# A change to a kernel

A Trainium2 kernel in Tile. Each change is traced through the code before it is run; then its result is given, and at the end why.

## The reference

~~~python
import numpy as np
import jax
import jax.numpy as jnp
def _softmax(x, axis=-1):
    return jax.nn.softmax(x, axis=axis)
def _gelu(x):
    return jax.nn.gelu(x, approximate=True)
def _silu(x):
    return jax.nn.silu(x)
def _sigmoid(x):
    return jax.nn.sigmoid(x)
def _layernorm(x, axis=-1, eps=1e-05):
    m = jnp.mean(x, axis=axis, keepdims=True)
    v = jnp.var(x, axis=axis, keepdims=True)
    return (x - m) / jnp.sqrt(v + eps)
def _scatter_add(tgt, idx, src, axis=0):
    return tgt.at[idx].add(src)
def _segment_sum(src, seg, n):
    return jax.ops.segment_sum(src, seg, n)
kernel_name = 'mk_adaln_ffn_d1_seqx_r4_637a3e'
def setup_inputs(seed: int=0):
    np.random.seed(seed)
    _w = jnp.asarray
    def _rec_inputs():
        import jax
        import jax.numpy as jnp
        _rk = jax.random.key(seed)
        x = -0.000125 + 0.9999 * jax.random.normal(jax.random.fold_in(_rk, 1), (32, 64, 256), jnp.float32)
        _lenS = 64 - jax.random.randint(jax.random.fold_in(_rk, 7), (32,), 0, max(1, 64 // 4) + 1, jnp.int32)
        _lenS2 = 64 - jax.random.randint(jax.random.fold_in(_rk, 8), (32,), 0, max(1, 64 // 4) + 1, jnp.int32)
        cond_1024 = jax.random.uniform(jax.random.fold_in(_rk, 11), (32, 256), jnp.float32, 0.0, 0.999927)
        return (x, cond_1024)
    x, cond_1024 = _rec_inputs()
    def _L0_cond_setup():
        import jax, jax.numpy as jnp
        import numpy as np
        DT = 0.001
        key = jax.random.key(seed)
        k1, k2 = jax.random.split(key)
        inputs = jax.random.normal(k1, (16, 512, 256), dtype=jnp.float32)
        initial_state = jax.random.uniform(k2, (16, 256), dtype=jnp.float32)
        return {'inputs': inputs, 'initial_state': initial_state}
    _L0_cond_all = _L0_cond_setup()
    _L0_cond_in = {k: v for k, v in _L0_cond_all.items() if k in ()}
    del _L0_cond_all
    def _L0_ffn_setup():
        import jax, jax.numpy as jnp
        import numpy as np
        HID, FFN, E, K = (256, 1024, 8, 2)
        CAP_FACTOR = 1.25
        key = jax.random.key(seed)
        k1, k2, k3, k4 = jax.random.split(key, 4)
        B, T = (4, 512)
        x = jax.random.normal(k1, (B, T, HID), dtype=jnp.float32)
        router_w = jax.random.normal(k2, (E, HID), dtype=jnp.float32) * 0.02
        w1 = jax.random.normal(k3, (E, HID, FFN), dtype=jnp.float32) * 0.02
        w2 = jax.random.normal(k4, (E, FFN, HID), dtype=jnp.float32) * 0.02
        return {'x': x, 'router_w': router_w, 'w1': w1, 'w2': w2}
    _L0_ffn_all = _L0_ffn_setup()
    _L0_ffn_in = {k: v for k, v in _L0_ffn_all.items() if k in ('router_w', 'w1', 'w2')}
    del _L0_ffn_all
    return {'x': x, 'cond_1024': cond_1024, 'L0_ffn_router_w': _L0_ffn_in['router_w'], 'L0_ffn_w1': _L0_ffn_in['w1'], 'L0_ffn_w2': _L0_ffn_in['w2']}
def reference(x, cond_1024, L0_ffn_router_w, L0_ffn_w1, L0_ffn_w2):
    import jax
    import jax.numpy as jnp
    def _L0_cond_ref(inputs, initial_state):
        import jax, jax.numpy as jnp
        import numpy as np
        DT = 0.001
        rates = jax.nn.relu(inputs) * DT
        c = initial_state[:, None, :] + jnp.cumsum(rates, axis=1)
        fl = jnp.floor(c)
        prev = jnp.concatenate([jnp.floor(initial_state)[:, None, :], fl[:, :-1, :]], axis=1)
        spikes = fl - prev
        return spikes / DT
    def _L0_ffn_ref(x, router_w, w1, w2):
        import jax, jax.numpy as jnp
        import numpy as np
        HID, FFN, E, K = (256, 1024, 8, 2)
        CAP_FACTOR = 1.25
        B, T, H = x.shape
        N = B * T
        x_flat = x.reshape(N, H)
        C = max(1, int(CAP_FACTOR * N / E * K))
        logits = x_flat @ router_w.T
        probs = jax.nn.softmax(logits, axis=-1)
        top_v, top_i = jax.lax.top_k(probs, K)
        top_v = top_v / jnp.sum(top_v, axis=-1, keepdims=True)
        out = jnp.zeros_like(x_flat)
        for k in range(K):
            eid = top_i[:, k]
            gate = top_v[:, k]
            onehot = jax.nn.one_hot(eid, E, dtype=jnp.int32)
            pos = jnp.take_along_axis(jnp.cumsum(onehot, axis=0), eid[:, None], axis=1)[:, 0] - 1
            keep = pos < C
            slot = jnp.where(keep, eid * C + pos, E * C)
            buf = jnp.zeros((E * C + 1, H), dtype=x.dtype).at[slot].add(x_flat * keep[:, None].astype(x.dtype))
            expert_in = buf[:E * C].reshape(E, C, H)
            h = jax.nn.gelu(jnp.einsum('ech,ehf->ecf', expert_in, w1), approximate=False)
            y = jnp.einsum('ecf,efh->ech', h, w2)
            tok = y.reshape(E * C, H)[jnp.minimum(slot, E * C - 1)]
            out = out + tok * (gate * keep.astype(x.dtype))[:, None]
        return out.reshape(B, T, H)
    x = x + _L0_ffn_ref(_L0_cond_ref(x, cond_1024), L0_ffn_router_w, L0_ffn_w1, L0_ffn_w2)
    return x
_drawn_inputs = setup_inputs
def setup_inputs(seed=0):
    import zlib
    import numpy as np
    out = dict(_drawn_inputs(seed))
    spreads = {}
    factors = {}
    for name, (base, spread) in spreads.items():
        noise = np.random.default_rng([zlib.crc32(name.encode()), seed]).standard_normal(out[name].shape)
        drawn = base * np.exp(spread * noise) if base else spread * noise
        out[name] = jnp.asarray(drawn.astype(out[name].dtype))
    for name, factor in factors.items():
        out[name] = (out[name] * factor).astype(out[name].dtype)
    return out
~~~

## The kernel

This version passes the check below. Parts that the changes do not touch are left out, as marked.

~~~python
from contextlib import ExitStack
import concourse.bass as bass
import concourse.tile as tile
from concourse import mybir
from concourse._compat import with_exitstack
from concourse.masks import make_identity, make_upper_triangular
F32 = mybir.dt.float32
BF16 = mybir.dt.bfloat16
I32 = mybir.dt.int32
U32 = mybir.dt.uint32
AF = mybir.ActivationFunctionType
ALU = mybir.AluOpType
AX = mybir.AxisListType
PSUM = bass.MemoryType.PSUM
DT = 0.001
# ... lines 16 to 21 left out
def adaln_ffn_kernel(
    ctx: ExitStack,
    tc: tile.TileContext,
    x: bass.AP,
    cond: bass.AP,
    router_w: bass.AP,
    w1: bass.AP,
    w2: bass.AP,
    out: bass.AP,
):
    nc = tc.nc
    P = 128
    B, T, H = x.shape
    E, _, FF = w1.shape
    N = B * T
    NB = N // P
    HC = H // P
    FC = FF // P
    WE = HC * FF
    assert WE == FC * H
    GB = 4
    xf = x.rearrange("b t h -> (b t) h")
    of = out.rearrange("b t h -> (b t) h")
    const = ctx.enter_context(tc.tile_pool(name="const", bufs=1))
    wpool = ctx.enter_context(tc.tile_pool(name="weights", bufs=1))
    dram = ctx.enter_context(tc.tile_pool(name="dram", bufs=1, space=bass.MemoryType.DRAM))
    cond_sb = const.tile([B, H], F32, name="cond_sb")
    nc.scalar.dma_start(cond_sb, cond)
    x_sb = const.tile([P, NB, H], F32, name="x_sb")
    for g in range(NB // GB):
        s = slice(g * GB, (g + 1) * GB)
        nc.sync.dma_start(x_sb[:, s, :], xf.rearrange("(i p) h -> p i h", p=P)[:, s, :])
    rw_sb = const.tile([E, H], F32, name="rw_sb")
    nc.scalar.dma_start(rw_sb, router_w)
    w2_sb = wpool.tile([P, E * WE], F32, name="w2_sb")
    for e in range(E):
        nc.sync.dma_start(
            w2_sb[:, e * WE : (e + 1) * WE].rearrange("p (c h) -> p c h", c=FC),
            w2[e].rearrange("(c p) h -> p c h", p=P),
        )
    for g in range(NB // GB):
        s = slice(g * GB, (g + 1) * GB)
        nc.sync.dma_start(of.rearrange("(i p) h -> p i h", p=P)[:, s, :], x_sb[:, s, :])
    spk_dram = dram.tile([N, H], F32, name="spk_dram")
    y_dram = dram.tile([tiles_at_most(N, E, 2) * P, H], F32, name="y_dram")
    shape = (B, T, H, E, FF)
    bad_i = const.tile([P, 1], I32, name="bad_i")
    sparse(tc, x_sb, cond_sb, rw_sb, w1.rearrange("e h f -> (e h) f"), w2_sb, of, bad_i, shape)
    bad = nc.values_load(
# ... lines 71 to 73 left out
        skip_runtime_bounds_check_because="it is a count of flags, at most 16 in a partition",
    )
    with tc.If(bad > 0):
        general(tc, x_sb, cond_sb, rw_sb, w1, w2_sb, out, spk_dram, y_dram, shape)
SB = 32
RE = 64
@with_exitstack
def sparse(ctx, tc, x_sb, cond_sb, rw_sb, w1r, w2_sb, of, bad_i, shape):
    nc = tc.nc
    P = 128
    B, T, H, E, FF = shape
    K = 2
    N = B * T
    NB = N // P
    HC = H // P
    FC = FF // P
    WE = HC * FF
    CAP = max(1, int(CAP_FACTOR * N / E * K))
    JT = NB * SB // P
    BT = NB // JT
    U = E // 2
    FAR = 4096.0
    assert E * H <= FAR
    sc = ctx.enter_context(tc.tile_pool(name="sc", bufs=1))
# ... lines 98 to 103 stand in the diff
        nc.gpsimd.memset(trib[j * T : (j + 1) * T, (j + 1) * T :], 0.0)
    selc = sc.tile([3 * B, B], BF16, name="selc")
    selt = sc.tile([3 * B, B, T], BF16, name="selt")
    nc.gpsimd.memset(selc, 0.0)
    def diagonal(ap, base, value):
        nc.gpsimd.affine_select(
# ... lines 110 to 113 left out
            base=base,
            pattern=[[-1, ap.shape[1]]],
            channel_multiplier=1,
# ... lines 117 to 119 left out
    for q in range(4):
        s = slice(q * B // 4, (q + 1) * B // 4)
        nc.vector.tensor_copy(selt[:, s, :], selc[:, s].unsqueeze(2).to_broadcast([3 * B, B // 4, T]))
    ident = sc.tile([P, P], F32, name="ident")
    make_identity(nc, ident)
    dm = sc.tile([P, P], BF16, name="dm")
    dmt = sc.tile([P, P], BF16, name="dmt")
    nc.gpsimd.memset(dm, 0.0)
    nc.gpsimd.memset(dmt, 0.0)
    for j in range(P // T):
        s = slice(j * T, (j + 1) * T)
        diagonal(dm[s, s], 0, 1.0)
        diagonal(dm[s, s], 1, -1.0)
        diagonal(dmt[s, s], 0, 1.0)
        diagonal(dmt[s, s], -1, -1.0)
    tri = sc.tile([P, P], BF16, name="tri")
    make_upper_triangular(nc, tri)
    ones = sc.tile([P, P], BF16, name="ones")
    nc.gpsimd.memset(ones, 1.0)
    def iota(out, pattern, base=0, channel_multiplier=0):
        nc.gpsimd.iota(
            out,
            pattern=pattern,
            base=base,
# ... lines 144 to 158 stand in the diff
        nc.gpsimd.memset(half[d * RE : (d + 1) * RE, d : d + 1], 1.0)
    w1_row = sc.tile([P, U], F32, name="w1_row")
    for d in range(2):
        iota(w1_row[d * RE : (d + 1) * RE, :], [[2 * H, U]], base=d * H + int(FAR))
    cols = sc.tile([P, HC, 4], BF16, name="cols")
    hid = sc.tile([P, HC], I32, name="hid")
    nc.gpsimd.iota(hid, pattern=[[P, HC]], base=0, channel_multiplier=1)
    nc.gpsimd.memset(cols[:, :, 0], 1.0)
    nc.gpsimd.tensor_copy(cols[:, :, 1], hid)
    hsq = sc.tile([P, HC], I32, name="hsq")
    nc.gpsimd.tensor_tensor(hsq, hid, hid, ALU.mult)
    nc.vector.tensor_scalar(hid, hsq, 8, None, ALU.logical_shift_right)
# ... lines 171 to 181 stand in the diff
    idx_s = sc.tile([P, U], U32, name="idx_s")
    def pieces(out3, of, tmp):
        nc.vector.tensor_copy(out3[0], of)
        nc.vector.tensor_tensor(tmp, of, out3[0], ALU.subtract)
        nc.vector.tensor_copy(out3[1], tmp)
        nc.vector.tensor_tensor(tmp, tmp, out3[1], ALU.subtract)
# ... lines 188 to 217 stand in the diff
                        selt[:, i * nb : (i + 1) * nb, :].rearrange("p b t -> p (b t)"),
                        con,
                        start=False,
                        stop=True,
                    )
                for v in range(2):
                    i = 4 * g + 2 * w + v
# ... lines 225 to 230 stand in the diff
        rwc = big.tile([P, HC, C], BF16, name="rwc")
        tp = small("rwt_ps", HC * E).rearrange("p (c e) -> p c e", e=E)
        for c in range(HC):
            nc.tensor.transpose(tp[:, c, :], rw_sb[:, c * P : (c + 1) * P], ident[:E, :E])
        nc.vector.tensor_scalar(rwt, tp, INV_DT, None, ALU.mult)
        pieces([rwc[:, :, c * E : (c + 1) * E] for c in range(3)], rwt, rtmp)
        nc.vector.tensor_copy(rwc[:, :, 3 * E :], cols)
        df = small("df", NB)
        nc.tensor.matmul(df, dm, sums, start=True, stop=True)
        live = big.tile([P, NB], BF16, name="live")
        nc.vector.tensor_scalar(live, df, 0.0, None, ALU.not_equal)
        rank = small("rank", NB)
# ... lines 243 to 275 stand in the diff
        for j in range(JT):
# ... lines 277 to 283 stand in the diff
                )
        tok_ps = small("tok_ps", JT)
# ... lines 286 to 316 stand in the diff
                cum_ps[:, k].rearrange("p j e -> p (j e)"),
                tri,
                oh[:, k].rearrange("p j e -> p (j e)"),
                start=True,
                stop=False,
            )
            for j in range(JT - 1):
                nc.tensor.matmul(
                    cum_ps[:, k, j + 1 :, :],
                    ones,
                    oh[:, k, j, :].unsqueeze(1).to_broadcast([P, JT - 1 - j, E]),
# ... lines 328 to 330 left out
            if k == 1:
                for j in range(JT):
                    nc.tensor.matmul(
                        cum_ps[:, k],
                        ones,
                        oh[:, 0, j, :].unsqueeze(1).to_broadcast([P, JT, E]),
# ... lines 337 to 339 left out
        info = big.tile([P, JT, 6], BF16, name="info")
        dec = big.tile([P, 2, JT], F32, name="dec")
        sums_h = big.tile([P, JT, 4], F32, name="sums_h")
        nc.vector.tensor_copy(sums_h, lg_ps[:, :, 3 * E :])
# ... lines 344 to 346 left out
        nc.vector.scalar_tensor_tensor(dec[:, 0], dec[:, 0], 2.0, dec[:, 1], ALU.mult, ALU.subtract)
        nc.vector.tensor_scalar(dec[:, 0], dec[:, 0], 0.0, None, ALU.max)
        root = nc.scalar.activation(dec[:, 0], dec[:, 0], AF.Sqrt)
        nc.vector.tensor_tensor(info[:, :, 0], dec[:, 0], s1c, ALU.add)
        nc.vector.scalar_tensor_tensor(info[:, :, 1], s1c, 2.0, info[:, :, 0], ALU.mult, ALU.subtract)
        nc.gpsimd.memset(info[:, :, 2], 1.0)
        nc.vector.tensor_scalar(info[:, :, 3], sums_h[:, :, 0], 1.5, None, ALU.is_ge)
# ... lines 354 to 392 stand in the diff
                nc.gpsimd.indirect_dma_start(
# ... lines 394 to 408 stand in the diff
        nc.vector.tensor_tensor(g1, g1, g0, ALU.mult)
        before = big.tile([P, JT], F32, name="before")
        tok = big.tile([P, JT], F32, name="tok")
        nc.vector.scalar_tensor_tensor(tok, blk, float(P), tok_ps, ALU.mult, ALU.add)
        nc.vector.tensor_reduce(before, cum_ps[:, 0], AX.X, ALU.add)
        nc.vector.scalar_tensor_tensor(before, tok, 1.0, before, ALU.add, ALU.subtract)
        t0_ps = small("t0_ps", E)
        for j in range(JT):
            nc.tensor.matmul(t0_ps, ones, oh[:, 0, j, :], start=(j == 0), stop=(j == JT - 1))
# ... lines 418 to 420 left out
        nc.vector.tensor_tensor(pos[:, 1, :], pos[:, 1, :], t0_ps[:, 1:2].to_broadcast([P, JT]), ALU.subtract)
        g = big.tile([P, K, JT, E], F32, name="g")
        for k, gk in enumerate((g0, g1)):
            nc.vector.tensor_tensor(g[:, k], oh[:, k], bc(gk, E), ALU.mult)
            nc.vector.scalar_tensor_tensor(
                g[:, k, :, k], pos[:, k, :], float(CAP), g[:, k, :, k], ALU.is_le, ALU.mult
# ... lines 427 to 429 left out
        gpc = big.tile([P, JT, E, 3], BF16, name="gpc")
        pieces([gpc[:, :, :, c] for c in range(3)], gsum, g[:, 0])
        gr_ps = small("gr_ps", U * 6).rearrange("p (u d c) -> p u d c", d=2, c=3)
        for u in range(U):
# ... lines 434 to 440 stand in the diff
                )
        gd = big.tile([P, U, 2], F32, name="gd")
        nc.vector.tensor_reduce(gd, gr_ps, AX.X, ALU.add)
        nc.vector.tensor_scalar(gd[:, :, 0], gd[:, :, 0], half[:, 0:1], None, ALU.mult)
        nc.vector.scalar_tensor_tensor(gate, gd[:, :, 1], half[:, 1:2], gd[:, :, 0], ALU.mult, ALU.add)
# ... lines 446 to 453 stand in the diff
    with ExitStack() as s2:
        fw = s2.enter_context(tc.tile_pool(name="fw", bufs=2))
        ps_ht = s2.enter_context(tc.tile_pool(name="ps_ht", bufs=3, space=PSUM))
        ps_e = s2.enter_context(tc.tile_pool(name="ps_e", bufs=1, space=PSUM))
        ps_y = s2.enter_context(tc.tile_pool(name="ps_y", bufs=2, space=PSUM))
        def first(u):
            h = fw.tile([P, FF], F32, name="h")
            ht = fw.tile([P, FC, P], F32, name="ht")
            for f in range(FF // 512):
                s = slice(f * 512, (f + 1) * 512)
                nc.vector.tensor_tensor(w1g[:, u, 0, s], w1g[:, u, 0, s], w1g[:, u, 1, s], ALU.add)
                nc.scalar.activation(h[:, s], w1g[:, u, 0, s], AF.Gelu, scale=INV_DT)
                ht_ps = ps_ht.tile([P, 4, P], F32, name="ht_ps")
                for q in range(4):
                    nc.tensor.transpose(ht_ps[:, q, :], h[:, (4 * f + q) * P : (4 * f + q + 1) * P], ident)
# ... lines 469 to 484 stand in the diff
                        y_ps[d * RE : (d + 1) * RE, :],
                        ht[:, q, d * RE : (d + 1) * RE],
                        w2_sb[:, w : w + H],
# ... lines 488 to 493 stand in the diff
        def give(u, y):
            o_ps = ps_y.tile([P, H], F32, name="o_ps")
            nc.tensor.matmul(o_ps, same[:, u, :], y, start=True, stop=True)
            o = fw.tile([P, H], F32, name="o")
            nc.vector.tensor_scalar(o, o_ps, use[:, u : u + 1], None, ALU.mult)
            nc.gpsimd.indirect_dma_start(
                out=of,
                out_offset=bass.IndirectOffsetOnAxis(ap=idx_s[:, u : u + 1], axis=0),
                in_=o,
# ... lines 503 to 509 stand in the diff
        twice = big.tile([P, U], F32, name="twice")
        nc.vector.tensor_reduce(twice, same[:, :, :RE], AX.X, ALU.add)
        nc.vector.tensor_scalar(twice, twice, half[:, 1:2], None, ALU.mult)
        nc.vector.tensor_tensor(use, ri[:, :, 2], twice, ALU.subtract)
# ... lines 514 to 516 left out
        nc.tensor.matmul(dr_ps, tri, dead, start=True, stop=True)
        drk = big.tile([P, 2], BF16, name="drk")
        nc.vector.tensor_tensor(drk, dr_ps, dead, ALU.mult)
        dsel = big.tile([P, 2, RE], BF16, name="dsel")
# ... lines 521 to 527 stand in the diff
        nc.tensor.matmul(dt_ps, dsel.rearrange("p d r -> p (d r)"), place, start=True, stop=True)
        dtok = big.tile([P, 1], F32, name="dtok")
        nc.vector.scalar_tensor_tensor(dtok, half[:, 1:2], float(P), dt_ps, ALU.mult, ALU.add)
        rtok = big.tile([P, U], F32, name="rtok")
        nc.vector.scalar_tensor_tensor(rtok, ri[:, :, 5], float(P), ri[:, :, 4], ALU.mult, ALU.add)
        nc.vector.tensor_scalar(rtok, rtok, dtok, None, ALU.subtract)
# ... lines 534 to 537 left out
        worst = big.tile([P, 8], F32, name="worst")
        def check(n, op, value, col, parts=P):
            nc.vector.tensor_scalar(
                flag[:parts, n : n + 1], worst[:parts, col : col + 1], value, None, op
            )
        nc.vector.tensor_reduce(worst[:B, 0:1], cond_sb, AX.X, ALU.max)
        nc.vector.tensor_reduce(worst[:B, 1:2], cond_sb, AX.X, ALU.min)
        check(0, ALU.is_ge, 1.0, 0, B)
        check(1, ALU.is_lt, 0.0, 1, B)
        nc.vector.tensor_reduce(worst[:, 3:4], rk, AX.X, ALU.max)
        check(3, ALU.is_gt, float(SB), 3)
        nc.vector.tensor_reduce(worst[:, 4:5], sums_h[:, :, 0], AX.X, ALU.max)
        check(4, ALU.is_gt, 2.5, 4)
        nc.vector.tensor_reduce(worst[:, 5:6], row2, AX.XYZ, ALU.max)
# ... lines 552 to 576 stand in the diff
        nc.vector.tensor_reduce(nbad, bad_ps, AX.X, ALU.add)
        nc.vector.tensor_copy(bad_i, nbad)
@with_exitstack
def general(ctx, tc, x_sb, cond_sb, rw_sb, w1, w2_sb, out, spk_dram, y_dram, shape):
    nc = tc.nc
    P = 128
    B, T, H, E, FF = shape
    K = 2
    N = B * T
    NB = N // P
    HC = H // P
    FC = FF // P
    WE = HC * FF
    CAP = max(1, int(CAP_FACTOR * N / E * K))
    NT = tiles_at_most(N, E, K)
    MAXT = -(-min(K * CAP, N) // P)
    GB = 4
    NG = NB // GB
    BG = GB * P // T
    of = out.rearrange("b t h -> (b t) h").rearrange("(i p) h -> p i h", p=P)
    gc = ctx.enter_context(tc.tile_pool(name="gc", bufs=1))
    w1_sb = gc.tile([P, E * WE], F32, name="w1_sb")
    for e in range(E):
        nc.sync.dma_start(
            w1_sb[:, e * WE : (e + 1) * WE].rearrange("p (c f) -> p c f", c=HC),
# ... lines 602 to 605 left out
    tri = gc.tile([P, P], F32, name="tri")
    make_upper_triangular(nc, tri)
    trib = gc.tile([P, P], F32, name="trib")
    make_upper_triangular(nc, trib)
    for j in range(P // T - 1):
        nc.gpsimd.memset(trib[j * T : (j + 1) * T, (j + 1) * T :], 0.0)
    ones = gc.tile([P, P], F32, name="ones")
    nc.gpsimd.memset(ones, 1.0)
    def iota_f(name, shape, pattern, base=0, channel_multiplier=0):
        t_i = gc.tile(shape, I32, name=name + "_i")
        nc.gpsimd.iota(t_i, pattern=pattern, base=base, channel_multiplier=channel_multiplier)
# ... lines 617 to 622 left out
    tok_id = iota_f("tok_id", [P, NB], [[P, NB]], channel_multiplier=1)
    rev_e = iota_f("rev_e", [P, E], [[-1, E]], base=E)
    slot_u = gc.tile([P, K, NB], U32, name="slot_u")
    gate = gc.tile([P, K, NB], F32, name="gate")
    idx_u = gc.tile([P, NT], U32, name="idx_u")
    off_i = gc.tile([P, NT], I32, name="off_i")
    with ExitStack() as s1:
        big = s1.enter_context(tc.tile_pool(name="big", bufs=1))
        work = s1.enter_context(tc.tile_pool(name="work", bufs=2))
        ps_c = s1.enter_context(tc.tile_pool(name="ps_c", bufs=2, space=PSUM))
        ps_t = s1.enter_context(tc.tile_pool(name="ps_t", bufs=2, space=PSUM))
        ps_1 = s1.enter_context(tc.tile_pool(name="ps_1", bufs=1, space=PSUM))
        initT = big.tile([P, HC, B], F32, name="initT")
        rwT = big.tile([P, HC, E], F32, name="rwT")
        for c in range(HC):
# ... lines 638 to 643 left out
        lg_ps = ps_1.tile([P, NB, E], F32, name="lg_ps")
        for g in range(NG):
            rates = work.tile([P, GB, H], F32, name="rates")
            nc.vector.tensor_scalar(
                rates, x_sb[:, g * GB : (g + 1) * GB, :], 0.0, DT, ALU.max, ALU.mult
            )
            spk = work.tile([P, HC, GB * P], F32, name="spk")
            for c in range(HC):
                cs = ps_c.tile([P, BG, T], F32, name="cs")
                csf = cs.rearrange("p b t -> p (b t)")
                for i in range(GB):
                    nc.tensor.matmul(
                        csf[:, i * P : (i + 1) * P],
                        rates[:, i, c * P : (c + 1) * P],
                        trib,
# ... lines 659 to 661 left out
                ini = initT[:, c, g * BG : (g + 1) * BG].unsqueeze(2)
                acc = work.tile([P, BG, T + 1], F32, name="acc")
                nc.vector.tensor_copy(acc[:, :, 0:1], ini)
                nc.vector.tensor_tensor(acc[:, :, 1:], cs, ini.to_broadcast([P, BG, T]), ALU.add)
                rnd = work.tile([P, BG, T + 1], I32, name="rnd")
                nc.vector.tensor_copy(rnd, acc)
                above = work.tile([P, BG, T + 1], F32, name="above")
                nc.vector.tensor_tensor(above, rnd, acc, ALU.is_gt)
                fl = acc
                nc.vector.tensor_tensor(fl, rnd, above, ALU.subtract)
                nc.vector.tensor_tensor(
                    spk[:, c, :].rearrange("p (b t) -> p b t", t=T),
                    fl[:, :, 1:],
                    fl[:, :, :T],
                    ALU.subtract,
                )
                nc.scalar.mul(spk[:, c, :], spk[:, c, :], INV_DT)
            spt = work.tile([P, GB, H], F32, name="spt")
            for i in range(GB):
                for c in range(HC):
                    nc.tensor.matmul(
                        lg_ps[:, g * GB + i, :],
# ... lines 684 to 686 left out
                        stop=(c == HC - 1),
                    )
                tp = ps_t.tile([P, 512], F32, tag="tp", name=f"tps{g}_{i}")
                for c in range(HC):
# ... lines 691 to 693 left out
                nc.scalar.copy(spt[:, i, :], tp[:, :H])
            nc.scalar.dma_start(
                spk_dram[g * GB * P : (g + 1) * GB * P, :].rearrange("(i p) h -> p i h", p=P), spt
            )
        def bc(ap, n):
            return ap.unsqueeze(2).to_broadcast([P, ap.shape[1], n])
        pr = big.tile([P, NB, E], F32, name="pr")
        red = big.tile([P, NB], F32, name="red")
        nc.vector.tensor_reduce(red, lg_ps, AX.X, ALU.max)
        nc.vector.tensor_tensor(pr, lg_ps, bc(red, E), ALU.subtract)
        nc.scalar.activation(pr, pr, AF.Exp)
        nc.vector.tensor_reduce(red, pr, AX.X, ALU.add)
        nc.vector.reciprocal(red, red)
        nc.vector.tensor_tensor(pr, pr, bc(red, E), ALU.mult)
        prf = pr.rearrange("p b e -> p (b e)")
        nc.vector.scalar_tensor_tensor(prf, prf, TINY, prf, ALU.is_ge, ALU.mult)
        oh = big.tile([P, K, NB, E], F32, name="oh")
        top = big.tile([P, K, NB], F32, name="top")
        tmp = big.tile([P, NB, E], F32, name="tmp")
        rev_bc = rev_e.unsqueeze(1).to_broadcast([P, NB, E])
        for k in range(K):
            nc.vector.tensor_reduce(top[:, k, :], pr, AX.X, ALU.max)
            nc.vector.tensor_tensor(tmp, pr, bc(top[:, k, :], E), ALU.is_equal)
            nc.vector.tensor_tensor(tmp, tmp, rev_bc, ALU.mult)
            nc.vector.tensor_reduce(red, tmp, AX.X, ALU.max)
            nc.vector.tensor_tensor(oh[:, k], tmp, bc(red, E), ALU.is_equal)
            if k < K - 1:
                ohf = oh[:, k].rearrange("p b e -> p (b e)")
                nc.vector.scalar_tensor_tensor(prf, ohf, -2.0, prf, ALU.mult, ALU.add)
        nc.vector.tensor_tensor(red, top[:, 0, :], top[:, 1, :], ALU.add)
        nc.vector.reciprocal(red, red)
        nc.vector.tensor_tensor(top, top, red.unsqueeze(1).to_broadcast([P, K, NB]), ALU.mult)
        ohf = oh.rearrange("p k b e -> p (k b e)")
        cum_ps = ps_1.tile([P, K * NB * E], F32, name="cum_ps")
        nc.tensor.matmul(cum_ps, tri, ohf, start=True, stop=True)
# ... lines 729 to 744 left out
        nc.vector.tensor_tensor(posf, sums.rearrange("p k b e -> p (k b e)"), tot.rearrange("p k b e -> p (k b e)"), ALU.subtract)
# ... lines 746 to 748 left out
        nc.vector.tensor_reduce(place, pos.rearrange("p k b e -> p (k b) e"), AX.X, ALU.add)
        keep = big.tile([P, K * NB], F32, name="keep")
        nc.vector.tensor_scalar(keep, place, float(CAP), None, ALU.is_le)
        nc.vector.tensor_tensor(
            gate.rearrange("p k b -> p (k b)"), top.rearrange("p k b -> p (k b)"), keep, ALU.mult
# ... lines 754 to 771 left out
        base = big.tile([P, K, E], F32, name="base")
# ... lines 773 to 801 left out
        hit = big.tile([P, K * NB, NT], F32, name="hit")
# ... lines 803 to 806 left out
        for j in range(K * NB):
            i = j % NB
            sel = work.tile([P, P], F32, name="sel")
# ... lines 810 to 816 left out
    with ExitStack() as s2:
        xp = s2.enter_context(tc.tile_pool(name="xp", bufs=4))
        hp = s2.enter_context(tc.tile_pool(name="hp", bufs=2))
# ... lines 820 to 822 left out
        ps_ht = s2.enter_context(tc.tile_pool(name="ps_ht", bufs=2, space=PSUM))
        ps_y = s2.enter_context(tc.tile_pool(name="ps_y", bufs=2, space=PSUM))
        def first(t):
            xg = xp.tile([P, H], F32, name="xg")
            nc.gpsimd.indirect_dma_start(
# ... lines 828 to 830 left out
                in_offset=bass.IndirectOffsetOnAxis(ap=idx_u[:, t : t + 1], axis=0),
# ... lines 832 to 857 left out
        def second(t, off, h):
            ht = hp.tile([P, FC, P], F32, name="ht")
            for f in range(FF // 512):
                ht_ps = ps_ht.tile([P, 4, P], F32, name="ht_ps")
                for j in range(4):
                    fc = 4 * f + j
                    nc.tensor.transpose(ht_ps[:, j, :], h[:, fc * P : (fc + 1) * P], ident)
                nc.vector.tensor_copy(ht[:, 4 * f : 4 * f + 4, :], ht_ps)
            y_ps = ps_y.tile([P, H], F32, name="y_ps")
            for fc in range(FC):
                nc.tensor.matmul(
                    y_ps,
                    ht[:, fc, :],
                    w2_sb[:, bass.ds(off + fc * H, H)],
                    start=(fc == 0),
                    stop=(fc == FC - 1),
                )
            y = yp.tile([P, H], F32, name="y")
            nc.scalar.copy(y, y_ps)
            nc.sync.dma_start(y_dram[t * P : (t + 1) * P, :], y)
# ... lines 878 to 884 left out
    with tc.tile_pool(name="op", bufs=4) as op:
        for i in range(NB):
            acc = x_sb[:, i, :]
            for k in range(K):
                yk = op.tile([P, H], F32, tag=f"yk{k}", name=f"yk{k}_{i}")
                nc.gpsimd.indirect_dma_start(
# ... lines 891 to 893 left out
                    in_offset=bass.IndirectOffsetOnAxis(ap=slot_u[:, k, i : i + 1], axis=0),
# ... lines 895 to 923 left out
~~~

## The check

Each version is built for the chip and then run in the instruction-level simulator with its race detector on. The run must end, and the outputs must be finite and agree with the reference within bounds. A version can fail by a data race, a semaphore race, a deadlock, NaN or inf, wrong values, a read of memory that it has not written, or a refusal by the build. The simulator fills memory that was never written with NaN and refuses most reads of bytes that still belong to an earlier tile. Tile gives a tile its slot at its first write; tiles of one tag take their slots in the order in which the code first writes them, while other ready work may be reordered; a deadlock over slots is found when the kernel is built.

## Change 1, to the kernel above

~~~diff
--- before.py
+++ after.py
@@ -98,6 +98,8 @@
     warm = sc.tile([P, 4], F32, name="warm")
     nc.vector.memset(warm, 0.0)
     nc.scalar.activation(warm, warm, AF.Sqrt)
+    busy = sc.tile([P, 512], BF16, name="busy")
+    nc.vector.memset(busy, 0.0)
     trib = sc.tile([P, P], F32, name="trib")
     make_upper_triangular(nc, trib)
     for j in range(P // T - 1):
@@ -144,15 +146,17 @@
             channel_multiplier=channel_multiplier,
             allow_small_or_imprecise_dtypes=True,
         )
-    iota_s = sc.tile([P, SB], BF16, name="iota_s")
-    iota(iota_s, [[1, SB]], base=1)
-    iota_r = sc.tile([P, RE], BF16, name="iota_r")
-    iota(iota_r, [[1, RE]], base=1)
+    iota_s = sc.tile([P, SB, BT], BF16, name="iota_s")
+    iota(iota_s, [[1, SB], [0, BT]], base=1)
+    iota_r = sc.tile([P, RE, JT], BF16, name="iota_r")
+    iota(iota_r, [[1, RE], [0, JT]], base=1)
     place = sc.tile([P, 1], BF16, name="place")
     iota(place, [[1, 1]], channel_multiplier=1)
     blk = sc.tile([P, JT], F32, name="blk")
-    for q in range(BT):
-        iota(blk[q * SB : (q + 1) * SB, :], [[BT, JT]], base=q)
+    blk_i = sc.tile([P, JT], I32, name="blk_i")
+    nc.gpsimd.iota(blk_i, pattern=[[0, JT]], base=0, channel_multiplier=1)
+    blk_j = sc.tile([P, JT], F32, name="blk_j")
+    iota(blk_j, [[BT, JT]])
     half = sc.tile([P, 2], F32, name="half")
     nc.gpsimd.memset(half, 0.0)
     for d in range(2):
@@ -171,11 +175,14 @@
     nc.vector.tensor_copy(cols[:, :, 2], hid)
     nc.vector.tensor_scalar(hid, hsq, 255, None, ALU.bitwise_and)
     nc.vector.tensor_copy(cols[:, :, 3], hid)
+    nc.vector.tensor_scalar(blk_i, blk_i, BT - 1, None, ALU.bitwise_and)
+    nc.vector.tensor_tensor(blk, blk_i, blk_j, ALU.add)
     gp = ctx.enter_context(tc.tile_pool(name="gp", bufs=1))
     w1g = gp.tile([P, U, 2, FF], F32, name="w1g")
-    for u in range(U):
-        nc.gpsimd.memset(w1g[:, u], 0.0)
-    hit = sc.tile([P, U, JT, 2, RE], BF16, name="hit")
+    def clear(u):
+        for k in range(2):
+            nc.scalar.copy(w1g[:, u, k, :], warm[:, 0:1].to_broadcast([P, FF]))
+    hit = sc.tile([P, U, 2, RE, JT], BF16, name="hit")
     gate = sc.tile([P, U], F32, name="gate")
     same = sc.tile([P, U, P], F32, name="same")
     use = sc.tile([P, U], F32, name="use")
@@ -188,30 +195,36 @@
         nc.vector.tensor_copy(out3[2], tmp)
     big = ctx.enter_context(tc.tile_pool(name="big", bufs=1))
     with ExitStack() as s1:
-        work = s1.enter_context(tc.tile_pool(name="work", bufs=2))
+        work = s1.enter_context(tc.tile_pool(name="work", bufs=6))
         ps_c = s1.enter_context(tc.tile_pool(name="ps_c", bufs=3, space=PSUM))
         ps_m = s1.enter_context(tc.tile_pool(name="ps_m", bufs=2, space=PSUM))
         ps_s = s1.enter_context(tc.tile_pool(name="ps_s", bufs=3, space=PSUM))
         def small(name, cols):
             t = ps_s.tile([P, 512], F32, tag="small", name=name)
             return t[:, :cols]
+        def spin(n):
+            for _ in range(n):
+                spin_ps = ps_m.tile([P, 512], F32, tag="mid", name="spin_ps")
+                nc.tensor.matmul(spin_ps, busy[:, :P], busy, start=True, stop=True)
+        spin(8)
         con = big.tile([3 * B, H], BF16, name="con")
         ctmp = big.tile([B, H], F32, name="ctmp")
         pieces([con[c * B : (c + 1) * B, :] for c in range(3)], cond_sb, ctmp)
         ge = big.tile([P, NB, H], BF16, name="ge")
         sums = big.tile([P, NB], BF16, name="sums")
         for g in range(NB // 4):
-            rel = work.tile([P, 4 * H], F32, name="rel")
-            nc.scalar.activation(
-                rel, x_sb[:, 4 * g : 4 * g + 4, :].rearrange("p i h -> p (i h)"), AF.Relu, scale=DT
-            )
             for w in range(2):
+                rel = work.tile([P, 2 * H], F32, name="rel")
+                b = 4 * g + 2 * w
+                nc.scalar.activation(
+                    rel, x_sb[:, b : b + 2, :].rearrange("p i h -> p (i h)"), AF.Relu, scale=DT
+                )
                 cs = ps_c.tile([P, 2, H], F32, name="cs")
                 for v in range(2):
                     i = 4 * g + 2 * w + v
                     nb = P // T
                     nc.tensor.matmul(
-                        cs[:, v, :], trib, rel[:, (2 * w + v) * H : (2 * w + v + 1) * H], start=True, stop=False
+                        cs[:, v, :], trib, rel[:, v * H : (v + 1) * H], start=True, stop=False
                     )
                     nc.tensor.matmul(
                         cs[:, v, :],
@@ -225,6 +238,8 @@
                     nc.vector.tensor_scalar(
                         ge[:, i, :], cs[:, v, :], 1.0, None, ALU.is_ge, ALU.add, accum_out=sums[:, i : i + 1]
                     )
+        clear(0)
+        clear(1)
         C = 3 * E + 4
         rwt = big.tile([P, HC, E], F32, name="rwt")
         rtmp = big.tile([P, HC, E], F32, name="rtmp")
@@ -243,33 +258,37 @@
         nc.tensor.matmul(rank, tri, live, start=True, stop=True)
         rk = big.tile([P, NB], BF16, name="rk")
         nc.vector.tensor_tensor(rk, rank, live, ALU.mult)
-        sel = big.tile([P, NB, SB], BF16, name="sel")
+        sel = big.tile([P, JT, SB, BT], BF16, name="sel")
         nc.vector.tensor_tensor(
             sel,
-            rk.unsqueeze(2).to_broadcast([P, NB, SB]),
-            iota_s.unsqueeze(1).to_broadcast([P, NB, SB]),
+            rk.rearrange("p (j q) -> p j q", q=BT).unsqueeze(2).to_broadcast([P, JT, SB, BT]),
+            iota_s.unsqueeze(1).to_broadcast([P, JT, SB, BT]),
             ALU.is_equal,
         )
-        sd_ps = ps_m.tile([P, NB * SB], F32, tag="mid", name="sd_ps")
-        nc.tensor.matmul(sd_ps, dmt, sel.rearrange("p i s -> p (i s)"), start=True, stop=True)
-        seld = big.tile([P, NB * SB], BF16, name="seld")
-        nc.vector.tensor_copy(seld[:, : NB * SB // 2], sd_ps[:, : NB * SB // 2])
-        nc.scalar.copy(seld[:, NB * SB // 2 :], sd_ps[:, NB * SB // 2 :])
-        spt = big.tile([P, HC, NB * SB], BF16, name="spt")
-        for c in range(HC):
-            sp_ps = ps_m.tile([P, NB * SB], F32, tag="mid", name=f"sp_ps{c}")
-            for i in range(NB):
-                nc.tensor.matmul(
-                    sp_ps[:, i * SB : (i + 1) * SB],
-                    ge[:, i, c * P : (c + 1) * P],
-                    seld[:, i * SB : (i + 1) * SB],
-                    start=True,
-                    stop=True,
-                )
-            if c == 0:
-                nc.scalar.copy(spt[:, c, :], sp_ps)
-            else:
-                nc.vector.tensor_copy(spt[:, c, :], sp_ps)
+        seld = big.tile([P, JT, SB, BT], BF16, name="seld")
+        for d in range(2):
+            s = slice(d * JT // 2, (d + 1) * JT // 2)
+            sd_ps = ps_m.tile([P, JT // 2 * P], F32, tag="mid", name=f"sd_ps{d}")
+            nc.tensor.matmul(sd_ps, dmt, sel[:, s].rearrange("p j s q -> p (j s q)"), start=True, stop=True)
+            copy = nc.vector.tensor_copy if d == 0 else nc.scalar.copy
+            copy(seld[:, s].rearrange("p j s q -> p (j s q)"), sd_ps)
+        spt = big.tile([P, JT, HC, P], BF16, name="spt")
+        for j in range(JT):
+            sp_ps = ps_m.tile([P, HC, SB, BT], F32, tag="mid", name=f"sp_ps{j}")
+            for c in range(HC):
+                for q in range(BT):
+                    nc.tensor.matmul(
+                        sp_ps[:, c, :, q],
+                        ge[:, j * BT + q, c * P : (c + 1) * P],
+                        seld[:, j, :, q],
+                        start=True,
+                        stop=True,
+                    )
+            copy = nc.vector.tensor_copy if j % 2 == 0 else nc.scalar.copy
+            copied = copy(spt[:, j].rearrange("p c s -> p (c s)"), sp_ps.rearrange("p c s q -> p (c s q)"))
+        with tc.issue_after(copied.ins):
+            clear(2)
+            clear(3)
         def bc(ap, n):
             return ap.unsqueeze(2).to_broadcast([P, ap.shape[1], n])
         lg_ps = small("lg_ps", JT * C).rearrange("p (j c) -> p j c", c=C)
@@ -277,7 +296,7 @@
             for c in range(HC):
                 nc.tensor.matmul(
                     lg_ps[:, j],
-                    spt[:, c, j * P : (j + 1) * P],
+                    spt[:, j, c, :],
                     rwc[:, c],
                     start=(c == 0),
                     stop=(c == HC - 1),
@@ -286,31 +305,36 @@
         for j in range(JT):
             nc.tensor.matmul(
                 tok_ps[:, j : j + 1],
-                sel[:, j * BT : (j + 1) * BT, :].rearrange("p i s -> p (i s)"),
+                sel[:, j].rearrange("p s q -> p (s q)"),
                 place,
                 start=True,
                 stop=True,
             )
-        valid = big.tile([P, JT], F32, name="valid")
         empty = big.tile([P, JT], F32, name="empty")
         lg = big.tile([P, JT, E], F32, name="lg")
-        red = big.tile([P, JT], F32, name="red")
-        lg2 = big.tile([P, JT, E], F32, name="lg2")
-        top = big.tile([P, JT], F32, name="top")
-        nd = big.tile([P, JT], F32, name="nd")
+        best = big.tile([P, JT, 8], F32, name="best")
+        two = big.tile([P, K, JT], F32, name="two")
         oh = big.tile([P, K, JT, E], BF16, name="oh")
         nc.vector.tensor_reduce(
             lg, lg_ps[:, :, : 3 * E].rearrange("p j (c e) -> p j e c", c=3), AX.X, ALU.add
         )
-        nc.vector.tensor_reduce(red, lg, AX.X, ALU.max)
-        nc.vector.tensor_scalar(valid, lg_ps[:, :, 3 * E], 0.5, None, ALU.is_ge)
-        nc.vector.tensor_tensor(lg, lg, bc(red, E), ALU.subtract)
-        nc.vector.scalar_tensor_tensor(oh[:, 0], lg, 0.0, bc(valid, E), ALU.is_ge, ALU.mult)
-        nc.vector.scalar_tensor_tensor(lg2, oh[:, 0], -1e30, lg, ALU.mult, ALU.add)
-        nc.vector.tensor_reduce(top, lg2, AX.X, ALU.max)
-        nc.vector.tensor_scalar(empty, valid, -1.0, 1.0, ALU.mult, ALU.add)
-        nc.vector.tensor_tensor(nd, top, empty, ALU.add)
-        nc.vector.tensor_tensor(oh[:, 1], lg2, bc(nd, E), ALU.is_equal)
+        nc.vector.tensor_scalar(empty, lg_ps[:, :, 3 * E], 0.5, None, ALU.is_lt)
+        for j in range(JT):
+            nc.vector.max(out=best[:, j, :], in_=lg[:, j, :])
+        nc.vector.scalar_tensor_tensor(
+            two,
+            empty.unsqueeze(1).to_broadcast([P, K, JT]),
+            1e30,
+            best[:, :, :K].rearrange("p j k -> p k j"),
+            ALU.mult,
+            ALU.add,
+        )
+        nc.vector.tensor_tensor(
+            oh,
+            lg.unsqueeze(1).to_broadcast([P, K, JT, E]),
+            two.unsqueeze(3).to_broadcast([P, K, JT, E]),
+            ALU.is_equal,
+        )
         cum_ps = small("cum_ps", K * JT * E).rearrange("p (k j e) -> p k j e", k=K, e=E)
         for k in range(K):
             nc.tensor.matmul(
@@ -354,39 +378,46 @@
         nc.vector.tensor_copy(info[:, :, 4], tok_ps)
         nc.gpsimd.tensor_copy(info[:, :, 5], blk)
         row2 = big.tile([P, K, JT, E], F32, name="row2")
-        row = big.tile([P, JT, E], BF16, name="row")
+        row = big.tile([P, U, 2, JT], BF16, name="row")
         nc.vector.tensor_tensor(row2, cum_ps, oh, ALU.mult)
-        nc.vector.tensor_tensor(row, row2[:, 0], row2[:, 1], ALU.add)
+        nc.vector.tensor_tensor(
+            row.rearrange("p u d j -> p (u d) j"),
+            row2[:, 0].rearrange("p j e -> p e j"),
+            row2[:, 1].rearrange("p j e -> p e j"),
+            ALU.add,
+        )
         ri_ps = small("ri_ps", U * 6).rearrange("p (u c) -> p u c", c=6)
-        idx = big.tile([P, 2, U], U32, name="idx")
-        at = big.tile([P, 2, U], F32, name="at")
+        idx = big.tile([P, U, 2], U32, name="idx")
+        at = big.tile([P, U, 2], F32, name="at")
+        def slots_to_rows(u, j):
+            return hit[:, u, :, :, j].rearrange("p d r -> p (d r)")
         def addresses(s, n):
-            for k in range(2):
-                nc.vector.scalar_tensor_tensor(
-                    at[:, k, s], ri_ps[:, s, k], 0.5, w1_row[:, s], ALU.mult, ALU.add
-                )
-            for k in range(2):
-                last = nc.vector.scalar_tensor_tensor(
-                    idx[:, k, s], ri_ps[:, s, 2 + k], -FAR, at[:, k, s], ALU.mult, ALU.add
-                )
-            return last
+            nc.vector.scalar_tensor_tensor(
+                at[:, s], ri_ps[:, s, 0:2], 0.5, bc(w1_row[:, s], 2), ALU.mult, ALU.add
+            )
+            return nc.vector.scalar_tensor_tensor(
+                idx[:, s], ri_ps[:, s, 2:4], -FAR, at[:, s], ALU.mult, ALU.add
+            )
         for u in range(U):
-            nc.vector.tensor_tensor(
+            struck = nc.vector.tensor_tensor(
                 hit[:, u],
-                row[:, :, 2 * u : 2 * u + 2].unsqueeze(3).to_broadcast([P, JT, 2, RE]),
-                iota_r.unsqueeze(1).unsqueeze(1).to_broadcast([P, JT, 2, RE]),
+                row[:, u].unsqueeze(2).to_broadcast([P, 2, RE, JT]),
+                iota_r.unsqueeze(1).to_broadcast([P, 2, RE, JT]),
                 ALU.is_equal,
             )
+            if u > 1:
+                tc.add_manual_dep(
+                    struck.ins,
+                    placed.ins.name,
+                    mybir.DependencyInfo(mybir.DependencyClass.NoSync, mybir.DependencyReason.DATA),
+                    reason="the first addresses go first",
+                )
             for j in range(JT):
-                nc.tensor.matmul(
-                    ri_ps[:, u, :],
-                    hit[:, u, j].rearrange("p d r -> p (d r)"),
-                    info[:, j, :],
-                    start=(j == 0),
-                    stop=(j == JT - 1),
+                told = nc.tensor.matmul(
+                    ri_ps[:, u, :], slots_to_rows(u, j), info[:, j, :], start=(j == 0), stop=(j == JT - 1)
                 )
             if u == 1:
-                addresses(slice(0, 1), 1)
+                placed = addresses(slice(0, 1), 1)
         placed = addresses(slice(1, U), U - 1)
         for u in range(U):
             for k in range(2):
@@ -394,15 +425,17 @@
                     out=w1g[:, u, k, :],
                     out_offset=None,
                     in_=w1r,
-                    in_offset=bass.IndirectOffsetOnAxis(ap=idx[:, k, u : u + 1], axis=0),
+                    in_offset=bass.IndirectOffsetOnAxis(ap=idx[:, u, k : k + 1], axis=0),
                     bounds_check=E * H - 1,
                     oob_is_err=False,
                 )
         s1.enter_context(tc.issue_after(placed.ins))
         g1 = big.tile([P, JT], F32, name="g1")
         g0 = big.tile([P, JT], F32, name="g0")
+        gap = big.tile([P, JT], F32, name="gap")
+        nc.vector.tensor_tensor(gap, best[:, :, 1], best[:, :, 0], ALU.subtract)
         with tc.issue_after(root.ins):
-            nc.scalar.activation(g1, top, AF.Exp)
+            nc.scalar.activation(g1, gap, AF.Exp)
         nc.scalar.activation(warm, g1, AF.Gelu)
         nc.vector.tensor_scalar(g0, g1, 1.0, None, ALU.add)
         nc.vector.reciprocal(g0, g0)
@@ -434,7 +467,7 @@
             for j in range(JT):
                 nc.tensor.matmul(
                     gr_ps[:, u].rearrange("p d c -> p (d c)"),
-                    hit[:, u, j].rearrange("p d r -> p (d r)"),
+                    slots_to_rows(u, j),
                     gpc[:, j, 2 * u : 2 * u + 2, :].rearrange("p d c -> p (d c)"),
                     start=(j == 0),
                     stop=(j == JT - 1),
@@ -446,8 +479,9 @@
         same_ps = ps_m.tile([P, U, P], F32, tag="mid", name="same_ps")
         for u in range(U):
             for j in range(JT):
-                h_uj = hit[:, u, j].rearrange("p d r -> p (d r)")
-                nc.tensor.matmul(same_ps[:, u, :], h_uj, h_uj, start=(j == 0), stop=(j == JT - 1))
+                h_uj = slots_to_rows(u, j)
+                with tc.issue_after(told.ins):
+                    nc.tensor.matmul(same_ps[:, u, :], h_uj, h_uj, start=(j == 0), stop=(j == JT - 1))
         nc.scalar.copy(same, same_ps)
         ri = big.tile([P, U, 6], F32, name="ri")
         nc.vector.tensor_copy(ri, ri_ps)
@@ -469,16 +503,20 @@
                 if f == 0:
                     last = nc.vector.tensor_copy(ht[:, 4 * f : 4 * f + 4, :], ht_ps)
                 else:
-                    nc.scalar.copy(ht[:, 4 * f : 4 * f + 4, :], ht_ps)
+                    turned = nc.scalar.copy(ht[:, 4 * f : 4 * f + 4, :], ht_ps)
             g = slice(u * NB // U, (u + 1) * NB // U)
-            with tc.issue_after(last.ins):
-                nc.vector.tensor_reduce(
-                    xmax[:, u : u + 1], x_sb[:, g, :].rearrange("p i h -> p (i h)"), AX.X, ALU.max
+            junk = fw.tile([P, NB // U * H], BF16, name="junk")
+            with tc.issue_after(turned.ins):
+                nc.scalar.activation(
+                    junk,
+                    x_sb[:, g, :].rearrange("p i h -> p (i h)"),
+                    AF.Relu,
+                    bias=xlim,
+                    accum_out=xhigh[:, u : u + 1],
                 )
             return ht, last
-        def second(u, ht):
-            y_ps = ps_y.tile([P, H], F32, name="y_ps")
-            for q in range(FC):
+        def second(u, ht, y_ps, qs):
+            for q in qs:
                 for d in range(2):
                     w = (2 * u + d) * WE + q * H
                     nc.tensor.matmul(
@@ -488,6 +526,7 @@
                         start=(q == 0),
                         stop=(q == FC - 1),
                     )
+        def gated(u, y_ps):
             y = fw.tile([P, H], F32, name="y")
             nc.vector.tensor_scalar(y, y_ps, gate[:, u : u + 1], None, ALU.mult)
             return y
@@ -503,7 +542,9 @@
                 in_offset=None,
                 compute_op=ALU.add,
             )
-        xmax = big.tile([P, U], F32, name="xmax")
+        xlim = big.tile([P, 1], F32, name="xlim")
+        nc.gpsimd.memset(xlim, -0.9 / (T * DT))
+        xhigh = big.tile([P, U], F32, name="xhigh")
         ahead = first(0)
         late = ExitStack()
         late.enter_context(tc.issue_after(ahead[1].ins))
@@ -521,7 +562,7 @@
         nc.vector.tensor_tensor(
             dsel,
             drk.unsqueeze(2).to_broadcast([P, 2, RE]),
-            iota_r.unsqueeze(1).to_broadcast([P, 2, RE]),
+            iota_r[:, :, 0].unsqueeze(1).to_broadcast([P, 2, RE]),
             ALU.is_equal,
         )
         dt_ps = ps_e.tile([P, 1], F32, tag="e", name="dt_ps")
@@ -552,25 +593,27 @@
         check(5, ALU.is_gt, float(RE), 5)
         cnt = big.tile([P, JT, E], F32, name="cnt")
         nc.vector.tensor_tensor(cnt, oh[:, 0], oh[:, 1], ALU.add)
+        red = big.tile([P, JT], F32, name="red")
         nc.vector.tensor_reduce(red, cnt, AX.X, ALU.add)
         nc.vector.tensor_reduce(worst[:, 6:7], red, AX.X, ALU.max)
         check(6, ALU.is_gt, 2.5, 6)
-        nc.vector.tensor_tensor(red, top, valid, ALU.mult)
-        nc.vector.tensor_reduce(worst[:, 7:8], red, AX.X, ALU.min)
+        nc.vector.tensor_reduce(worst[:, 7:8], gap, AX.X, ALU.min)
         check(7, ALU.is_lt, -60.0, 7)
         late.close()
         done = None
         for u in range(U):
             ht = ahead[0]
+            y_ps = ps_y.tile([P, H], F32, name="y_ps")
+            second(u, ht, y_ps, range(FC // 2))
+            if done is not None:
+                give(*done)
             if u + 1 < U:
                 ahead = first(u + 1)
-            y = second(u, ht)
-            if done is not None:
-                give(*done)
-            done = u, y
+            second(u, ht, y_ps, range(FC // 2, FC))
+            done = u, gated(u, y_ps)
         give(*done)
-        nc.vector.tensor_reduce(worst[:, 2:3], xmax, AX.X, ALU.max)
-        check(2, ALU.is_gt, 0.9 / (T * DT), 2)
+        nc.vector.tensor_reduce(worst[:, 2:3], xhigh, AX.X, ALU.max)
+        check(2, ALU.is_gt, 0.0, 2)
         bad_ps = ps_e.tile([P, 10], F32, tag="e", name="bad_ps")
         nc.tensor.matmul(bad_ps, ones, flag, start=True, stop=True)
         nbad = big.tile([P, 1], F32, name="nbad")
~~~

### Trace

1. The hunks in order, with B=32, T=64, H=256, E=8, FF=1024, NB=16, JT=4, BT=4, U=4, SB=32, RE=64.
   - `busy` [128,512] bf16 is added.
   - `iota_s`, `iota_r` gain an inner axis; `blk` comes from `blk_i`, `blk_j`.
   - `w1g` is cleared by `clear(u)` on ScalarE; `hit` becomes [P,U,2,RE,JT].
   - `work` goes to 6 buffers, `rel` halves, and `spin(8)` uses tag `mid`.
   - `sel`, `seld`, `spt`, `sp_ps` are laid out (j, s, q).
   - `best`, `two` replace `valid`, `top`, `nd`, `lg2`.
   - `row`, `idx`, `at` are re-laid; manual dependencies and `issue_after` are added.
   - `gap` feeds Exp.
   - `junk`, `xlim`, `xhigh` replace `xmax`.
   - `second` is split around `give` and `first`.

2. Clearing. `warm` is memset to 0 and passed through Sqrt, whose zero input has a special result, so it stays 0 in the function's own terms. `clear` copies `warm[:, 0:1]` over 1024 columns, twice per u, so all of `w1g` is written before the gathers. The later write `nc.scalar.activation(warm, g1, AF.Gelu)` stands after all four clears in the code, so the tracked write-after-read orders it. Gathers that skip out-of-range rows still find zeros, through the tracked write-after-write.

3. Spin tiles. Eight [P,512] F32 tiles use the two `mid` slots; each is one bank. Nobody reads them, so does a slot get stuck? A release depends on all accessors, here a single matmul, so the next tile proceeds. `busy` is written by VectorE under that name before the first read. PSUM remains 3+2+3=8 banks.

4. The (j,s,q) layout. `rk` viewed [P,4,4], unsqueezed at 2, is [P,4,32,4]; `iota_s` [P,32,4] unsqueezed at 1 matches. Three free axes also occurred in the old `hit` operand. `sd_ps0` takes j=0,1 and `sd_ps1` j=2,3, 256 columns each. For j=0, c=0, q=0 the output is `sp_ps[:, 0, :, 0]`, 32 columns at step 4; the last trip is j=3, c=1, q=3 with block 15. Every matmul has `start=True, stop=True`; the Trainium skill's PSUM page says a start clears bits, not data, so earlier columns survive, and all 256 columns are written before the copy.

5. Block numbers. Output partition p is s*4+q, so the token block is 4j + (p & 3). `blk_i` is p, masked with 3; `blk_j` is 4j; their sum at p=5, j=3 is 13, which is q=1 of group 3. `tok_ps` uses `sel[:, j]` in the same (s q) order. These agree.

6. Does anything else assume token order along slots? `tri` sums over partitions, and `before` is `tok + 1` minus the summed `cum_ps[:, 0]`, which estimates silent tokens ahead. Formerly slots ran block by block, hence in token order; now four blocks interleave by rank. Row assignment needs only unique numbers, and stays sound. The comparison `pos ... float(CAP) ... is_le` does use the count, with CAP=640.

7. How far off is it? About 0.0255 of the 256 channels cross 1 per batch row, near 6.5 spikes over 64 tokens, so about 13 live tokens per 128. Position 640 in experts 0 and 1 is reached near token 700, in block 5 (j=1, q=1), at rank about 6 or 7. True count within the group is about 13+6.5; the interleaved one about 24. The position is thus off by roughly five. Only a live token choosing expert 0 first, or expert 1 second, inside that narrow window changes its keep bit; the density is about 0.1/8 per token, so the expected number is near 0.06 per k. The inexactness is real, but probably touches no token. The lines forming `pos` are partly left out.

8. Choosing two experts. `best` gets the eight sorted values of an 8-element row. `two` is `empty*1e30 + best[k]`: 0*1e30 adds nothing for a live slot, and an empty slot compares 0 with 1e30, giving no hit. A tie at the top gives both experts in both k, count 4, and check 6 fires. `gap` is best1−best0, at most 0; an empty slot gives 0, so Exp and the −60 check are safe. `valid` and `top` disappear from every printed use; unseen lines cannot be checked.

9. Rows and addresses. `row.rearrange("p u d j -> p (u d) j")` is [P,8,4], as are the permuted `row2` halves. `hit[:, u]` takes `row[:, u]` broadcast [P,2,64,4]. `slots_to_rows` merges d (step 256) with r (step 4) into 128 columns. `addresses` handles [P,n,2] with one PSUM input each; `idx[:, u, k:k+1]` is [P,1]. `bc` is defined earlier.

10. Added ordering. `struck` for u=2,3 is tied to `placed` of u=1, on VectorE; `placed` needs only the u=0 matmuls, whose `hit` is written before. No ring. `copied` at j=3 is the ScalarE copy, the same engine as `clear(2)`. `told` is the last row matmul and precedes the `same` matmuls on TensorE. For tag `small`, `ri_ps` needs a slot of three: `lg_ps` is released by its reads, none of which needs `ri_ps`, so building finds no cycle there.

11. Second phase. `xlim` is −14.06 and is written before `first(0)`; Relu(x+xlim) summed exceeds 0 exactly when some x exceeds 14.06. `xhigh` gets all four columns. `y_ps` stays open over `give` and the transposes; those write other tiles, thus other banks, so no start clears its bits. q=0..3 then 4..7 complete each group, with d=0,1 in different quadrants. `y_ps` and `o_ps` take 4 banks, `ps_ht` 3, `ps_e` 1: 8.

12. Space: `junk` adds 4 KiB, `rel` 4 KiB, `busy` 1 KiB; the sum in `sparse` is far under 208 KiB, at roughly 169.

13. Forecast. The one weakness is the interleaved slot order behind `before`, which may misjudge a token close to capacity but most likely meets none. The riskiest new access is the strided `sp_ps[:, c, :, q]` write, closed by `start=True, stop=True` on disjoint columns. A pass is expected, with wrong values as the next possibility.

Verdict before the run: it passes the check (chance of passing: 74 in 100).

### Result

The version gave wrong values.

~~~text
output 0 (32, 64, 256): relative error 5.967e-02 (under 2e-2 is asked for); farthest at (11, 8, 210): 24.232961654663086 for -0.2825673222541809
~~~

## Trying a fix

Step 7 found it and weighed it too lightly. The farthest element, (11, 8, 210), is flat token 712, in block 5, beside the capacity edge. `cum_ps` must count in token order; a reordered triangle supplies that without giving up the (s, q) layout.

~~~diff
--- before.py
+++ after.py
@@ -178,4 +178,10 @@
     nc.vector.tensor_scalar(blk_i, blk_i, BT - 1, None, ALU.bitwise_and)
     nc.vector.tensor_tensor(blk, blk_i, blk_j, ALU.add)
+    slot_col = sc.tile([P, SB, BT], F32, name="slot_col")
+    iota(slot_col, [[BT, SB], [P, BT]])
+    slot_row = sc.tile([P, 1], F32, name="slot_row")
+    nc.vector.scalar_tensor_tensor(slot_row, blk[:, 0:1], float(P - 1), place, ALU.mult, ALU.add)
+    slot_tri = sc.tile([P, SB, BT], BF16, name="slot_tri")
+    nc.vector.tensor_scalar(slot_tri, slot_col, slot_row, None, ALU.is_ge)
     gp = ctx.enter_context(tc.tile_pool(name="gp", bufs=1))
     w1g = gp.tile([P, U, 2, FF], F32, name="w1g")
@@ -340,5 +346,5 @@
             nc.tensor.matmul(
                 cum_ps[:, k].rearrange("p j e -> p (j e)"),
-                tri,
+                slot_tri.rearrange("p s q -> p (s q)"),
                 oh[:, k].rearrange("p j e -> p (j e)"),
                 start=True,
~~~

Slot p = 4s + q gets the key 127q + p = 128q + 4s, and its column gets the same, so `slot_tri` sums by block, then by rank: token order within a group. The `ones` matmuls already order the groups. `rank` and `dr_ps` keep `tri`, since their partitions are tokens. The constants are exact small integers and take under 1 KiB. A second wrong token behind this one is the main risk; a pass is likely. Chance of passing: 88 in 100.

The patched version passed the check.

The pass confirms that slot order in `cum_ps` was the fault; the patched version was not run on a chip. The patch cures it and gives up no part of the change, at the price of three small constants. The lines forming `dead` and the first lines forming `pos` are left out, so two points are inferred: that `dr_ps` has tokens on its partitions, and that `before` enters `pos`. Writing `sp_ps`, `tok_ps` and `blk` in (q, s) order is another place to mend.

## Why change 1 failed

A triangular matmul counts in partition order, while the reference's `jnp.cumsum(onehot, axis=0)` counts in token order; the two must agree wherever the count meets a hard capacity. The rule comes from the code. Before the change, blocks of 32 partitions stood in token order, which made `tri` correct. A chip would compute the same wrong counts.

The trace in hindsight. Steps 6 and 7 reached the cause: "four blocks interleave by rank", and a position that goes wrong near the capacity.

The error was to turn a wrong count into a pass through "the expected number is near 0.06 per k". That is an average over random draws, while a run has one draw. Nothing printed placed the live tokens outside the window, and no printed flag tests slot order. Step 13's "most likely meets none" assumed the same.

The message's 5.967e-02 is about the size that one flipped contribution among some 200 live tokens would give, if it is a ratio of norms, since sqrt(1/200) is 0.07. The patched version passed with the count's order as its one repair, so no second fault showed.

Step 10's "needs only the u=0 matmuls" is too narrow. The u=1 matmuls stand before `placed` in the code and write the PSUM bank that it reads, and Tile orders two engines on one bank of a tile, so `placed` waits for them too. There is still no ring, since only u=2 and u=3 are tied to `placed`.

To carry over. When a change permutes the order of items across partitions, check every triangular-matrix prefix sum over them against the order the reference counts in. An inexact count compared with a hard capacity is a fault even if few tokens seem likely to meet it.
